# A change to a kernel

A Trainium2 kernel in raw Bass. Each change is traced through the code before it is run; then its result is given, and at the end why.

## The inputs

The reference program's inputs, by name, type and shape:

~~~text
L0_attn_x: float32 [4, 512, 128]
L0_attn_Wq: float32 [128, 128]
L0_attn_bq: float32 [128]
L0_attn_Wk: float32 [128, 128]
L0_attn_bk: float32 [128]
L0_attn_Wv: float32 [128, 256]
L0_attn_bv: float32 [256]
L0_attn_Wg: float32 [128, 256]
L0_attn_bg: float32 [256]
L0_attn_Wo: float32 [256, 128]
L0_attn_bo: float32 [128]
L0_ffn_wqkv: float32 [2, 128, 1536]
L0_ffn_q_scale: float32 [2, 64]
L0_ffn_k_scale: float32 [2, 64]
L0_ffn_wo: float32 [2, 512, 128]
L0_ffn_ln_g: float32 [2, 128]
L0_ffn_ln_b: float32 [2, 128]
L0_ffn_w1: float32 [2, 128, 682]
L0_ffn_b1: float32 [2, 682]
L0_ffn_w2: float32 [2, 341, 128]
L0_ffn_b2: float32 [2, 128]
L1_attn_Wk: float32 [128, 128]
L1_attn_Wq: float32 [128, 128]
L1_attn_Wv: float32 [128, 128]
L1_attn_Wo: float32 [128, 128]
L1_attn_bo: float32 [128]
L1_attn_kln_g: float32 [8]
L1_attn_kln_b: float32 [8]
L1_attn_qln_g: float32 [8]
L1_attn_qln_b: float32 [8]
L1_ffn_w1_w: float32 [512, 128]
L1_ffn_w1_s: float32 [512]
L1_ffn_w2_w: float32 [512, 128]
L1_ffn_w2_s: float32 [512]
L1_ffn_h1_w: float32 [512, 512]
L1_ffn_h1_s: float32 [512]
L1_ffn_h2_w: float32 [512, 512]
L1_ffn_h2_s: float32 [512]
L1_ffn_w3_w: float32 [128, 512]
L1_ffn_w3_s: float32 [128]
~~~

## The kernel

This version passes the check below. Parts that the changes do not touch are left out, as marked.

~~~python
from contextlib import ExitStack
import concourse.bass as bass
from concourse import mybir
ALU = mybir.AluOpType
ACT = mybir.ActivationFunctionType
F32 = mybir.dt.float32
F32R = mybir.dt.float32r
I32 = mybir.dt.int32
BF16 = mybir.dt.bfloat16
AX = mybir.AxisListType.X
P = 128
S = 512
NT = 4
G = 8
D = 128
# ... lines 16 to 22 left out
    at, out = 0, {}
# ... lines 24 to 34 left out
ROWS, ROWS_WIDTH = offsets(
    [("bvg1", 512), ("bo1", D), ("b2_0", D), ("b2_1", D), ("bo3", D), ("s3", D),
     ("g3", 256), ("b3", 256), ("qs0", 256), ("qs1", 256)])
CONSTS, CONSTS_WIDTH = offsets(
# ... lines 39 to 45 stand in the diff
def build(nc, x, wts, rows, consts, out):
    with ExitStack() as ctx:
        def sb(name, shape, dt=F32):
            return ctx.enter_context(nc.sbuf_tensor(name, shape, dt))
        def sem(name):
            return ctx.enter_context(nc.semaphore(name))
        W = sb("weights", [P, WEIGHTS_WIDTH])
        R = sb("rowconsts", [P, ROWS_WIDTH])
        C = sb("consts_sb", [P, CONSTS_WIDTH])
        xM = sb("x_tokens", [P, G, D])
        xi = sb("x_inner", [P, G, D])
        hT = sb("x_features", [P, 2, S + 1])
# ... lines 58 to 63 stand in the diff
        vareps = sb("vareps", [P, 4])
        rstd = sb("rstd", [P, 4])
        qS = sb("q_strips", [P, 2, S], F32R)
        qS2 = sb("q_strips_shifted", [P, 2, S], F32R)
        kS = sb("k_strips", [P, 3, S], F32R)
        later_bf = sb("later_bf", [P, P], BF16)
        gb3 = sb("gain_bias3", [P, 512])
        neg3 = sb("negmax3", [P, 16], F32R)
# ... lines 72 to 84 left out
        def c_(name):
            a, n = CONSTS[name]
            return C[:, a:a + n]
        ident = c_("ident")
# ... lines 89 to 109 left out
        qx1 = [a1[n].rearrange("p (c s) -> p c s", c=4) for n in ("qx", "scaled")]
        x_in = a1["PT"][:, 0:G * D].rearrange("p (g d) -> p g d", g=G)
        PT1 = a1["PT"].rearrange("p (i h d) -> p i h d", i=2, h=H1)
# ... lines 113 to 119 stand in the diff
        straight2 = a2["qk"][:, 2048:3072]
        swapped2 = a2["qk"][:, 3072:4096]
        gel2 = a2["qk"][:, 0:1024].rearrange("p (i d) -> p i d", i=2)
        hh2 = a2["qk"][:, 1024:4096].rearrange("p (b k s) -> p b k s", b=2, k=3)
        qT2 = a2["qT"].rearrange("p (i m d) -> p i m d", i=2, m=4)
        sm2 = a2["sm"].rearrange("p (i h j) -> p i h j", i=2, h=H2)
        PT2 = a2["PT"].rearrange("p (i h j) -> p i h j", i=2, h=H2)
        vA2 = a2["vA"].rearrange("p (i h d) -> p i h d", i=4, h=H2)
        vS2 = a2["vS"].rearrange("p (i h d) -> p i h d", i=4, h=H2)
        o2 = a2["o"].rearrange("p (i h d) -> p i h d", i=2, h=H2)
        oT2 = a2["oT"].rearrange("p (i m d) -> p i m d", i=2, m=4)
        hn2 = a2["hn"].rearrange("p (i d) -> p i d", i=2)
# ... lines 132 to 153 left out
        banks = ctx.enter_context(nc.psum_tensor("bank", [P, 8 * 512], F32))
# ... lines 155 to 167 left out
        EARLY, BETWEEN, RESULTS, ENDING = range(4)
        cleared = {when: [] for when in (EARLY, BETWEEN, RESULTS, ENDING)}
        def counter(name, when=EARLY):
            s = sem(name)
            cleared[when].append(s)
            return s
# ... lines 174 to 179 left out
        pe_xT, xT_ready = counter("pe_xT", BETWEEN), counter("xT_ready", BETWEEN)
        var_ready, rstd_ready = counter("var_ready", ENDING), counter("rstd_ready", ENDING)
        xM_ready = counter("xM_ready", BETWEEN)
        (pe_qk1, qk1_scaled, qkT_ready, pe_vg, gate_pre, gate_ready, pe_kM, kM_ready, ones_ready, pads1_ready,
         xb1_ready, qx_ready, pe_sc, PT1_ready, pe_o1, oE_ready, pe_back, pe_kv, state_ready, on_ready, gvar_ready,
         grstd_ready, cg_ready, y_ready, pe_yT, yT_ready, pe_wo1, z1_ready) = (counter(n) for n in (
             "pe_qk1", "qk1_scaled", "qkT_ready", "pe_vg", "gate_pre", "gate_ready", "pe_kM", "kM_ready",
             "ones_ready", "pads1_ready", "xb1_ready", "qx_ready", "pe_sc", "PT1_ready", "pe_o1", "oE_ready",
             "pe_back", "pe_kv", "state_ready", "on_ready", "gvar_ready", "grstd_ready", "cg_ready", "y_ready", "pe_yT", "yT_ready",
# ... lines 189 to 201 stand in the diff
         pe_B, E_ready, pe_V, oS_ready, pe_oS, oN_ready, pe_oN, oNT_ready, pe_wo3, z3_ready) = (counter(n) for n in (
             "strips_blank", "centred3", "pe_qkv3", "cen3_ready", "sq3_ready", "ss3_read", "v3_ready", "scaled3",
             "affine3", "affine_step", "strips_ready", "pe_qS", "pe_kS", "qS_ready", "kS_ready", "pe_A", "mx_ready",
             "negmax_ready", "pe_qS2", "qS2_ready", "pe_B", "E_ready", "pe_V", "oS_ready", "pe_oS", "oN_ready",
             "pe_oN", "oNT_ready", "pe_wo3", "z3_ready"))
        xb3_ready = counter("xb3_ready")
        hi_placed = counter("hi_placed")
        kept3 = counter("kept3")
        shifted3 = counter("shifted3")
# ... lines 211 to 216 left out
        def take(pe, key, until, bank=None):
            if bank is None:
                bank = turn[0] % 7
                turn[0] += 1
            for s, v in last[bank] or []:
                pe.wait_ge(s, v)
            last[bank] = until
            place[key] = bank
            return psum[bank]
        def held(key):
            return psum[place[key]]
        def hn_seen(n):
            l, g = divmod(n, G)
            return (2 + G) * l + 2 + g + 1
# ... lines 231 to 278 left out
        SECOND_AT = (3, 0)
        LN1, LN2, LN3, LN4 = 0, 8, 32, 40
# ... lines 281 to 287 stand in the diff
        block = ctx.enter_context(nc.Block())
        @block.tensor
        def _(pe):
            def transposes(bank, sources, n=None):
                for i, src in enumerate(sources):
                    mm = pe.transpose(bank[:, i * P:(i + 1) * P], src, ident)
                return mm
            def features(c, b, ready, count, bank=None, src=xM):
                bank = take(pe, ("xT", c), [(xT_ready, c + 1)], bank=bank)
                pe.wait_ge(ready, count)
                transposes(bank, [src[:, 4 * b + t, :] for t in range(NT)]).then_inc(pe_xT, 1)
# ... lines 299 to 302 left out
            def project_heads(g):
# ... lines 304 to 306 left out
                for k in range(2):
                    mm = pe.matmul(bank[:, 0:P], yT1[:, g % 2, k * P:(k + 1) * P],
                                   w_("wo1")[:, k * P:(k + 1) * P], start=(k == 0), stop=(k == 1))
                mm.then_inc(pe_wo1, 1)
            def retention():
# ... lines 312 to 319 left out
                def values_gates(b):
                    pe.wait_ge(centred1, CENTRED1)
                    for t in range(NT):
                        g = 4 * b + t
                        bank = take(pe, ("vg", g), [(gate_pre, g + 1)], bank=BANK1["vg"][g])
                        pe.matmul(bank[:], hT[:, b, tile(t)], w_("vg1"), start=True, stop=True).then_inc(pe_vg, 1)
# ... lines 326 to 329 left out
                def scores(g):
# ... lines 331 to 333 left out
                    for r in range(4):
                        bank = take(pe, ("sc", g, r), [(PT1_ready, 4 * g + r + 1)], bank=r)
                        rows = slice(32 * r, 32 * r + 32)
                        pe.matmul(bank[:].rearrange("p (c q) -> p c q", c=4), kT1[rows, b, t * P:(t + 1) * P],
                                  qx1[b][rows, :, t * P:(t + 1) * P], start=True, stop=True).then_inc(pe_sc, 1)
                def outputs(g):
# ... lines 340 to 349 left out
                    for r in range(4):
                        pe.wait_ge(PT1_ready, 4 * g + r + 1)
                        for c in range(4):
                            mm = pe.matmul(bank[32 * c:32 * c + 32, r * P:(r + 1) * P], v1[:, g, 4 * r + c, :],
                                           PT1[:, g % 2, 4 * r + c, :], start=(t == 0 and r == 0), stop=(r == 3),
                                           skip_group_check=True)
# ... lines 356 to 384 left out
            def window_layer(l):
                src = xM if l == 0 else xi
                def window_features(b):
# ... lines 388 to 393 left out
                    transposes(bank, [src[:, 4 * b + j, :] for j in range(NT)]).then_inc(pe_hT, 1)
                for s in range(G + 5):
# ... lines 396 to 401 left out
                    if g < G:
# ... lines 403 to 409 left out
                        project(n, 1, "k", pe_k, (swapped_ready, 2 * n + 2))
                        if n < 2:
# ... lines 412 to 426 stand in the diff
                        project(n, 2, "v", pe_v, (vA_ready, n + 1))
                        if n < 2:
# ... lines 429 to 442 left out
                    if 0 <= g < G:
                        n = G * l + g
                        pe.wait_ge(o_ready, 2 * n + 2)
                        bank = take(pe, ("oT", n), [(oT_ready, n + 1)], bank=BANK2["oT"])
                        transposes(bank, [o2[:, g % 2, 2 * i:2 * i + 2, :].rearrange("p h d -> p (h d)")
                                          for i in range(4)]).then_inc(pe_oT, 1)
# ... lines 449 to 456 left out
                    if 0 <= g < G:
# ... lines 458 to 460 left out
                        first = 0 if g % NT == 0 else 1
                        if n == 0:
                            pe.wait_ge(tables_ready, 1)
# ... lines 464 to 472 stand in the diff
                                for w in range(2):
                                    mm = pe.matmul(bank[64 * w:64 * w + 64, m * P:(m + 1) * P],
                                                   qT2[rows, g % 2, m, 64 * w:64 * w + 64],
                                                   kk2[rows, g % 2, m, 64 * w:64 * w + P],
                                                   start=False, stop=True, skip_group_check=True)
                                if m == 3:
                                    mm.then_inc(pe_S, 1)
                    g = s - 3
                    if 0 <= g < G:
                        n = G * l + g
                        bank = take(pe, ("wo2", n), [(xa_ready, n + 1)], bank=BANK2["wo2"])
                        pe.wait_ge(oT_ready, n + 1)
                        for k in range(4):
                            mm = pe.matmul(bank[:, 0:P], oT2[:, g % 2, k, :],
                                           w_(f"wo2_{l}")[:, k * P:(k + 1) * P], start=(k == 0), stop=(k == 3))
                        mm.then_inc(pe_wo2, 1)
                    g = s - 2
                    if 0 <= g < G:
                        n = G * l + g
                        pe.wait_ge(vA_ready, n + 1)
                        pe.wait_ge(vS_landed[n % 4], vS_count[n])
                        for c in range(2):
                            pe.wait_ge(PT2_ready, 2 * n + c + 1)
                            bank = take(pe, ("O", n, c), [(o_ready, 2 * n + c + 1)], bank=BANK2["O"][c])
                            for i in range(4):
                                h = 4 * c + i
                                for w, v in ((0, vS2), (1, vA2)):
                                    mm = pe.matmul(bank[64 * w:64 * w + 64, 65 * i:65 * i + 65],
                                                   PT2[:, g % 2, h, 64 * w:64 * w + 64], v[:, n % 4, h, :],
                                                   start=True, stop=True)
                            mm.then_inc(pe_O, 1)
# ... lines 504 to 511 left out
            def narrowed(l, b):
                pe.wait_ge(hh_ready, 3 * (2 * l + b) + 3)
                for t in range(NT):
# ... lines 515 to 519 left out
                    for kb, K in enumerate(KB):
                        mm = pe.matmul(bank[:, at:at + P], hh2[0:K, b, kb, t * P:(t + 1) * P],
# ... lines 522 to 530 left out
            def normed(l, g):
# ... lines 532 to 537 left out
                mm = pe.transpose(held(("hT", i))[:, t * P:(t + 1) * P], hn2[:, g % 2, :], ident)
                mm.then_inc(pe_hT, 1)
            def causal():
# ... lines 541 to 576 left out
                def first_pass(fills):
                    for f in fills:
# ... lines 579 to 583 left out
                        for n in range(2):
                            rows = slice(64 * p + 32 * n, 64 * p + 32 * n + 32)
                            for t, at in A_GROUPS[group]:
                                pe.matmul(psum[2 * i + n][:, at:at + (t + 1) * P], qS[rows, u % 2, t * P:(t + 1) * P],
                                          kS[rows, u % 3, 0:(t + 1) * P], start=(at == 0), stop=False,
                                          skip_group_check=True)
# ... lines 590 to 730 left out
        def _(dve):
# ... lines 732 to 742 left out
            def norm_apply(k, dst, src):
                dve.wait_ge(rstd_ready, k + 1)
                return dve.tensor_scalar(dst, src, meanvar[:, k % 4, 0:1], rstd[:, k % 4:k % 4 + 1],
                                         ALU.subtract, ALU.mult)
# ... lines 747 to 829 left out
                    link(dve.tensor_reduce(a1["ss"], sq1[:], AX, ALU.add))
                    if g >= 2:
                        dve.wait_ge(grstd_ready, g - 1)
                    dve.tensor_scalar(gvar1[:, g % 2, :], a1["ss"], 1.0 / V1, EPS, ALU.mult, ALU.add)\
# ... lines 834 to 851 left out
            def gated_hidden(l, b, kb):
                i, K = 3 * (2 * l + b) + kb, KB[kb]
                dve.wait_ge(gel_ready, i + 1)
                dve.wait_ge(pe_wa, i + 1)
                dve.scalar_tensor_tensor(out=hh2[0:K, b, kb, :], in0=held(("wa", i))[0:K, :],
                                         scalar=w_(f"b1_{l}")[0:K, kb:kb + 1], in1=gel2[0:K, i % 2, :],
                                         op0=ALU.add, op1=ALU.mult).then_inc(hh_ready, 1)
            def window_layer(l):
                src = xM if l == 0 else xi
                if l == 0:
                    dve.wait_ge(tables_ready, 1)
                else:
                    centre_weights()
# ... lines 865 to 885 stand in the diff
                        t = g % NT
                        if n < 3:
# ... lines 888 to 900 left out
                        for i, name in enumerate("qk"):
# ... lines 902 to 908 left out
                            dve.tensor_tensor(swap[:, :, 32:64], raw[:, :, 0:32],
                                              table2[:, l, 1, t, i:i + 1, 32:64].to_broadcast([P, H2, 32]),
                                              ALU.mult).then_inc(swapped_ready, 1)
                        if n == 0:
                            gated(G - 1)
                        if g in FIRST_TILES:
                            dve.wait_ge(swapped_ready, 2 * n + 2)
                            dve.tensor_tensor(straight2, straight2, swapped2, ALU.add).then_inc(rot_ready, 1)
# ... lines 917 to 920 left out
                            for half, done in ((1, qn_ready), (0, q_ready)):
                                at = slice(512 * half, 512 * half + 512)
                                ins = dve.tensor_tensor(qk2[:, g % 2, at].rearrange("p (h d) -> p h d", d=D2),
                                                        straight2[:, at].rearrange("p (h d) -> p h d", d=D2),
                                                        rn2[:, g % 2, H2 * half:H2 * half + H2].unsqueeze(2)
# ... lines 926 to 931 stand in the diff
                        if n:
                            dve.wait_ge(P_ready, 2 * n)
                        for c in range(2):
                            dve.wait_ge(pe_S, 2 * n + c + 1)
                            scores = held(("S", n, c))[:].rearrange("p (h j) -> p h j", h=4)
                            dve.tensor_reduce(a2["nb"][:, 4 * c:4 * c + 4], scores, AX, ALU.max, negate=True)\
                                .then_inc(shift_ready, 1)
                    g = s - 3
                    if 0 <= g < G:
                        n = G * l + g
                        dve.wait_ge(pe_wo2, n + 1)
                        dve.tensor_tensor(xi[:, g, :], held(("wo2", n))[:, 0:P], src[:, g, :], ALU.add)\
                            .then_inc(xa_ready, 1)
                    g = s - 2
                    if 0 <= g < G:
                        n = G * l + g
                        if n >= 2:
                            dve.wait_ge(pe_oT, n - 1)
                        for c in range(2):
                            dve.wait_ge(pe_O, 2 * n + c + 1)
                            o = held(("O", n, c))[:, 0:260].rearrange("p (h d) -> p h d", h=4)
                            rs = a2["rs"][:, 4 * c:4 * c + 4].unsqueeze(2)
                            link(dve.reciprocal(rs, o[:, :, D2:D2 + 1]))
                            dve.tensor_tensor(o2[:, g % 2, 4 * c:4 * c + 4, :], o[:, :, 0:D2],
                                              rs.to_broadcast([P, 4, D2]), ALU.mult).then_inc(o_ready, 1)
# ... lines 957 to 965 left out
            def fed_normed(g):
                norm_apply(LN2 + 2 * G + g, xM[:, g, :], xi[:, g, :]).then_inc(xM_ready, 1)
            def fed_forward(l, b):
                dve.wait_ge(xb2_ready, 2 * l + b + 1)
                for t in range(NT):
# ... lines 971 to 978 left out
                    dve.tensor_tensor(xi[:, g, :], fed, xi[:, g, :], ALU.add).then_inc(xf_ready, 1)
# ... lines 980 to 987 left out
                link(dve.tensor_reduce(a2["rn"], qk, AX, ALU.add))
                link(dve.tensor_scalar(mean, mean, 1.0 / D3, None, ALU.mult))
                dve.tensor_tensor(qk, qk, mean.to_broadcast([P, 32, D3]), ALU.subtract).then_inc(centred3, 1)
            def causal():
                def stats3(g):
                    dve.wait_ge(sq3_ready, g + 1)
                    ss = a3["ss"]
# ... lines 995 to 997 left out
                def roots():
                    v, y = a3["z"][:, 0:128], a3["rs"]
                    half, t = a3["z"][:, 128:256], a3["t"]
# ... lines 1001 to 1008 left out
                def scale(g):
                    dve.wait_ge(cen3_ready, g + 1)
                    n, flat = cen3[:, g % NT], cen3[:, g % NT].rearrange("p h d -> p (h d)")
                    ins = dve.tensor_tensor(n, n, rs3[:, g % NT, :].unsqueeze(2).to_broadcast([P, 32, D3]), ALU.mult)
# ... lines 1013 to 1026 left out
                def maxima(f):
                    u, group, p = fill_of(f)
                    dve.wait_ge(pe_A, f + 1)
                    scores = pair_view(place["A", f])
                    for t, at in A_GROUPS[group]:
                        ins = dve.tensor_reduce(mx3[:, u % 2, t, 2 * p:2 * p + 2], scores[:, :, at:at + (t + 1) * P],
                                                AX, ALU.max)
                    ins.then_inc(mx_ready, 1)
                def negated(u):
                    b, quad = divmod(u, 4)
                    dve.wait_ge(mx_ready, NF * (u + 1))
                    mx = mx3[:, u % 2]
# ... lines 1039 to 1146 left out
        def _(act):
            def evac(dst, src):
                return act.activation(dst, src, ACT.Copy)
            def features(c, b):
                act.wait_ge(pe_xT, c + 1)
                evac(hT[:, b, 1:S + 1], held(("xT", c))[:]).then_inc(xT_ready, 1)
# ... lines 1153 to 1157 left out
            def retention():
# ... lines 1159 to 1166 left out
                def expand(b):
                    act.wait_ge(qkT_ready, 4 if b else 1)
                    act.wait_ge(consts_loaded[1], 16)
                    for c in range(4):
                        ins = act.activation(qx1[b][:, c, :], qT1[:, b, :], ACT.Copy, scale=c_("headmask")[:, c:c + 1])
                    ins.then_inc(qx_ready, 1)
# ... lines 1173 to 1188 left out
            def window_layer(l):
                def window_features(b):
                    i = 4 * l + b
# ... lines 1192 to 1198 stand in the diff
                    if g < G:
                        n = G * l + g
                        if g == 0:
# ... lines 1202 to 1211 left out
                        if n >= 4:
                            act.wait_ge(pe_O, 2 * (n - 2))
                        evac(vA2[:, n % 4, :, 0:D2], held(("v", n))[:].rearrange("p (h d) -> p h d", h=H2))\
                            .then_inc(vA_ready, 1)
# ... lines 1216 to 1218 left out
                    if 0 <= g < G:
                        n = G * l + g
                        act.wait_ge(pe_kT, n + 1)
                        src = held(("kT", n))[:].rearrange("p (m d) -> p m d", m=4)
                        if n:
                            act.wait_ge(pe_S, 2 * n)
                        ins = evac(kk2[:, g % 2, :, 64:192], src)
                        if g % NT < NT - 1:
                            ins = evac(kk2[:, (g + 1) % 2, :, 0:64], src[:, :, 64:P])
                        ins.then_inc(kk_ready, 1)
# ... lines 1229 to 1231 left out
                        evac(qT2[:, g % 2].rearrange("p m d -> p (m d)"), held(("qT", n))[:]).then_inc(qT_ready, 1)
                    g = s - 3
                    if 0 <= g < G:
                        n = G * l + g
                        act.wait_ge(pe_oT, n + 1)
                        if n >= 2:
                            act.wait_ge(pe_wo2, n - 1)
                        evac(oT2[:, g % 2].rearrange("p m d -> p (m d)"), held(("oT", n))[:]).then_inc(oT_ready, 1)
                    g = s - 2
                    if 0 <= g < G:
                        n = G * l + g
                        if n >= 2:
                            act.wait_ge(pe_O, 2 * (n - 1))
                        for c in range(2):
# ... lines 1246 to 1251 stand in the diff
                        if n >= 2:
                            act.wait_ge(pe_PT, 2 * (n - 1))
                        for c in range(2):
                            act.wait_ge(shift_ready, 2 * n + c + 1)
                            for m in range(4):
                                h = 2 * m + c
# ... lines 1258 to 1264 stand in the diff
                act.wait_ge(pe_hT, (2 + G) * l + 2 + NT * (b + 1))
                act.activation(hT[:, b, 1:S + 1], held(("hT", i))[:], ACT.Identity,
                               bias=w_(f"ln2_{l}")[:, 1:2], scale=w_(f"ln2_{l}")[:, 0:1]).then_inc(hT_ready, 1)
            def gelu(l, b, kb):
                i, K = 3 * (2 * l + b) + kb, KB[kb]
                act.wait_ge(pe_wg, i + 1)
                if i >= 2:
                    act.wait_ge(hh_ready, i - 1)
# ... lines 1273 to 1279 stand in the diff
            def causal():
                def projected(g):
# ... lines 1282 to 1302 left out
                def gather(b):
                    act.wait_ge(pe_oN, b + 1)
                    evac(hT[:, b, 1:S + 1], held(("oN", b))[:]).then_inc(oNT_ready, 1)
# ... lines 1306 to 1367 left out
            def hidden(i):
# ... lines 1369 to 1371 left out
                act.activation(silu4[:, i % 2, :], held(("f1", i))[:], ACT.Silu,
                               scale=w_("s4")[:, i % 4:i % 4 + 1]).then_inc(silu_ready, 1)
            def mlp():
                def wide(name, dst, done, ready, at, b, ks):
                    for k in ks:
                        i = 4 * b + k
                        act.wait_ge(done, i + 1)
                        act.activation(dst[:, b, k, :], held((name, i))[:], ACT.Gelu,
                                       scale=w_("s4")[:, at + k:at + k + 1]).then_inc(ready, 1)
# ... lines 1381 to 1402 left out
        def _(pool):
            def root(k):
                pool.wait_ge(var_ready, k + 1)
                pool.tensor_tensor(rstd[:, k % 4:k % 4 + 1], vareps[:, k % 4:k % 4 + 1], neghalf[:], ALU.pow)\
                    .then_inc(rstd_ready, 1)
            def tables():
                pool.wait_ge(consts_loaded[2], 16)
                pool.wait_ge(rows_loaded[1], 16)
# ... lines 1411 to 1416 stand in the diff
                for l in range(2):
                    gains = r_(f"qs{l}").rearrange("p (k d) -> p k d", k=4)
                    for k in range(4):
                        ins = pool.tensor_tensor(table2[:, l, k % 2, :, k // 2, :], rot2[:, k, :, :],
                                                gains[:, k:k + 1, :].to_broadcast([P, NT, D2]), ALU.mult)
                ins.then_inc(tables_ready, 1)
            def retention():
# ... lines 1424 to 1428 left out
                for b in range(2):
# ... lines 1430 to 1433 left out
                    for side, dst in ((0, qT1), (1, kT1)):
                        pool.wait_ge(qk1_scaled, 4 * b + 2 * side + 2)
                        pool.tensor_tensor(dst[:, b, :], scaled1[:, 2 * side, :], scaled1[:, 2 * side + 1, :],
                                           ALU.add).then_inc(qkT_ready, 1)
                tables()
                for s in range(G):
# ... lines 1440 to 1442 left out
                    if g < G:
# ... lines 1444 to 1451 left out
                        pool.tensor_tensor(grstd1[:, g % 2, :], gvar1[:, g % 2, :],
                                           neghalf[:].to_broadcast([P, H1]), ALU.pow).then_inc(grstd_ready, 1)
                    if s >= 3 and s - 3 < G:
                        root(LN1 + s - 3)
            def pads():
                pool.wait_ge(pe_o1, G)
                pool.memset(kk2[:, 0, :, 0:64], 0.0)
                pool.memset(vS2[:], 0.0)
                pool.drain().then_inc(settle, 1)
                pool.memset(vS2[:, :, :, D2:D2 + 1], 1.0)
                pool.memset(vA2[:, :, :, D2:D2 + 1], 1.0)
                pool.drain().then_inc(pads_ready, 1)
            def window_layer(l):
# ... lines 1465 to 1472 stand in the diff
                            blank_keys_queries()
                    if l == 1 and s == G + 2:
                        blank_values()
                    g = s
                    if g < G:
                        n = G * l + g
                        pool.wait_ge(ss_ready, n + 1)
                        pool.tensor_tensor(rn2[:, g % 2, :], ss2[:, g % 2, :], neghalf[:].to_broadcast([P, 16]),
                                           ALU.pow).then_inc(rn_ready, 1)
                        if g not in FIRST_TILES:
                            pool.wait_ge(rn_ready, n + 1)
                            for half, rotated, done, seen in ((1, rot_ready, qn_ready, pe_kT),
                                                              (0, q_rotated, q_ready, pe_qT)):
                                at = slice(512 * half, 512 * half + 512)
                                pool.wait_ge(swapped_ready, 2 * n + 1 + half)
                                pool.tensor_tensor(straight2[:, at], straight2[:, at], swapped2[:, at], ALU.add)\
# ... lines 1489 to 1491 left out
                                    pool.wait_ge(seen, n - 1)
                                pool.tensor_tensor(qk2[:, g % 2, at].rearrange("p (h d) -> p h d", d=D2),
# ... lines 1494 to 1503 stand in the diff
                if l == 0:
                    ins.then_inc(xb2_ready, 1)
                else:
                    ins.then_inc(pool_step, 1)
                    pool.wait_ge(pool_step, b + 1)
                    pool.tensor_tensor(xi[:, half, :], xi[:, half, :], xM[:, half, :], ALU.add).then_inc(xb2_ready, 1)
            def blank_keys_queries():
                pool.wait_ge(pe_O, 4 * G)
# ... lines 1512 to 1514 left out
            def blank_values():
                pool.wait_ge(pe_oT, 2 * G)
# ... lines 1517 to 1524 left out
            def causal():
                def affine(g):
                    pool.wait_ge(scaled3, g - 1)
                    flat = cen3[:, g % NT].rearrange("p h d -> p (h d)")
                    pool.tensor_tensor(flat, flat, gb3[:, 0:256], ALU.mult).then_inc(affine_step, 1)
                    pool.wait_ge(affine_step, g - 1)
                    pool.tensor_tensor(flat, flat, gb3[:, 256:512], ALU.add).then_inc(shifted3, 1)
                def keep(f):
                    u, group, p = fill_of(f)
                    pool.wait_ge(E_ready, f + 1)
                    for t, at in B_GROUPS[group]:
                        diagonal = PT3[group][:, 2 * p:2 * p + 2, at:at + P]
                        ins = pool.affine_select(out=diagonal, in_=diagonal, pattern=[[0, 2], [1, P]],
                                                 compare_op=ALU.is_ge, fill=0.0, base=0, channel_multiplier=-1)
                    ins.then_inc(kept3, 1)
# ... lines 1540 to 1560 left out
            with pool.Fori(0, 2) as it:
# ... lines 1562 to 1568 left out
                pool.tensor_tensor(w3s, w_("w3").rearrange("p (c d) -> p c d", c=4),
                                   r_("s3").unsqueeze(1).to_broadcast([P, 4, D]), ALU.mult).then_inc(w3s_ready, 1)
                for g in range(G):
                    root(LN4 + g)
# ... lines 1573 to 1578 stand in the diff
            sp.dma_start(arena[:, STAGING:STAGING + MASKS_WIDTH], consts[:, CONSTS_WIDTH:]).then_inc(masks_loaded, 16)
            sp.dma_start(R[:, 0:ROW_CUTS[1]], rows[:, 0:ROW_CUTS[1]].to_broadcast([P, ROW_CUTS[1]]))\
                .then_inc(rows_loaded[0], 16)
            sp.dma_start(W[:, WEIGHT_CUTS[1]:WEIGHT_CUTS[2]], wts[:, WEIGHT_CUTS[1]:WEIGHT_CUTS[2]]).then_inc(loaded[1], 16)
            sp.wait_ge(x_first[1], 16)
            sp.wait_ge(loaded[0], 16)
            sp.wait_ge(consts_loaded[1], 16)
            sp.dma_start(C[:, CONST_CUTS[2]:CONST_CUTS[3]], consts[:, CONST_CUTS[2]:CONST_CUTS[3]])\
                .then_inc(consts_loaded[2], 16)
            sp.dma_start(R[:, ROW_CUTS[1]:], rows[:, ROW_CUTS[1]:].to_broadcast([P, ROWS_WIDTH - ROW_CUTS[1]]))\
                .then_inc(rows_loaded[1], 16)
            for i in range(2, 5):
                sp.dma_start(W[:, WEIGHT_CUTS[i]:WEIGHT_CUTS[i + 1]], wts[:, WEIGHT_CUTS[i]:WEIGHT_CUTS[i + 1]])\
                    .then_inc(loaded[i], 16)
            sp.sem_inc(xi_free)
# ... lines 1594 to 1610 stand in the diff
                sp.wait_ge(rstd_ready, LN3 + G)
                for s in cleared[EARLY]:
                    sp.sem_clear(s)
                for b in range(2):
                    sp.dma_start(x_in[:, 4 * b:4 * b + 4, :], x[2 + b].rearrange("(t p) d -> p t d", p=P))\
                        .then_inc(x_first[b], 16)
                for g in range(G):
                    b, t = divmod(g, NT)
                    if g == NT:
                        for s in cleared[BETWEEN]:
                            sp.sem_clear(s)
                    sp.wait_ge(out_ready, g + 1)
                    sp.dma_start(out[2 * it + b].rearrange("(t p) d -> p t d", p=P)[:, t, :], xi[:, g, :])\
                        .then_inc(stored, 16)
                    if g == NT:
                        for s in cleared[RESULTS]:
                            sp.sem_clear(s)
                sp.wait_ge(arrived, 4 * (it + 1))
                sp.sem_inc(settle)
                for s in cleared[ENDING]:
                    sp.sem_clear(s)
                sp.drain().then_inc(go, 1)
                sp.wait_ge(stored, 16 * G)
                sp.sem_clear(stored)
                sp.sem_inc(xi_free)
            for b in range(2):
                sp.wait_ge(x_first[b], 16)
def _layout(inp):
# ... lines 1639 to 1647 left out
    def cols(*vs):
# ... lines 1649 to 1677 left out
    rows = np.ascontiguousarray(np.concatenate([r[n] for n in ROWS])[None, :])
# ... lines 1679 to 1700 left out
    half = np.arange(0, D2, 2, dtype=f32)
# ... lines 1702 to 1704 left out
    base = (half + 0.4 * D2) / (1.4 * D2)
    scale = base[None, :].astype(np.float64) ** ((pos - S // 2) / float(WIN // 2))[:, None]
    scale = np.concatenate([scale, scale], 1)
    sgn = np.where(np.arange(D2) < D2 // 2, -1.0, 1.0)
    tabs = [np.cos(fr) * scale * 8.0, np.sin(fr) * sgn * scale * 8.0, np.cos(fr) / scale, np.sin(fr) * sgn / scale]
    c["rot2"] = np.stack([t.reshape(NT, P, D2).transpose(1, 0, 2) for t in tabs], 1)
    q_, k_ = i[:, None] % WIN, i[None, :]
    allowed = (k_ >= q_) & (k_ <= q_ + WIN)
# ... lines 1713 to 1719 stand in the diff
def kernel(**inputs):
    import concourse.bacc as bacc
    from concourse.bass_utils import run_bass_kernel_spmd
# ... lines 1723 to 1729 left out
~~~

## The check

Each version is built for the chip and then run in the instruction-level simulator with its race detector on. The run must end, and the outputs must be finite and agree with the reference within bounds. A version can fail by a data race, a semaphore race, a deadlock, NaN or inf, wrong values, a read of memory that it has not written, or a refusal by the build. The simulator fills memory that was never written with NaN and refuses most reads of bytes that still belong to an earlier tile.

## Change 1, to the kernel above

~~~diff
--- before.py
+++ after.py
@@ -39,7 +39,7 @@
     [("ident", 128), ("rot1", 4 * S), ("headmask", 4), ("statemask", H1 * (V1 + 1)), ("chunkdecay", 1),
      ("causal1", 128), ("band_first", 128), ("band", 128),
      ("rot2", NT * 4 * D2),
-     ("shift", 128), ("carry", 128)])
+     ("carry", 128)])
 MASKS_WIDTH = P
 CONST_CUTS = [0, CONSTS["rot1"][0], CONSTS["band_first"][0], CONSTS_WIDTH]
 ROW_CUTS = [0, ROWS["b2_0"][0], ROWS_WIDTH]
@@ -58,6 +58,7 @@
         table2 = sb("rotary2", [P, 2, 2, NT, 2, D2])
         band_bf = sb("band_bf", [P, 2, P], BF16)
         ident_bf = sb("ident_bf", [P, P], BF16)
+        twin_bf = sb("twin_bf", [P, P], BF16)
         neghalf = sb("neghalf", [P, 1])
         stats = sb("bn", [P, 12])
         meanvar = sb("meanvar", [P, 4, 2])
@@ -113,7 +114,7 @@
         VA = H2 * (D2 + 1)
         a2 = carve([("kk", 2 * 4 * 192), ("sq", 1024), ("qT", 2 * S), ("gap", 512), ("qk", 4096), ("sm", 2 * 1024),
                     ("PT", 2 * 1024), ("vA", 4 * VA), ("vS", 4 * VA), ("o", 1024), ("oT", 1024), ("hn", 256),
-                    ("ss", 32), ("rn", 32), ("mx", 8), ("rs", 8), ("nb", 8)])
+                    ("ss", 32), ("rn", 32), ("mx", 8), ("rs", 8), ("nb", 8), ("nm", 2)])
         kk2 = a2["kk"].rearrange("p (i m j) -> p i m j", i=2, m=4)
         sq2 = a2["sq"]
         qk2 = a2["qk"][:, 0:2048].rearrange("p (i d) -> p i d", i=2)
@@ -189,13 +190,15 @@
              "pe_wo1", "z1_ready"))
         (pads_ready, pe_hT, hT_ready, pe_q, pe_k, pe_v, sq_ready, ss_ready, rn_ready, qn_ready, swapped_ready,
          rot_ready, q_rotated, q_ready, pe_qT, pe_kT, qT_ready, kk_ready, vA_ready, pe_S, shift_ready, P_ready, pe_PT,
-         PT2_ready, pe_O, o_ready, pe_oT, oT_ready, pe_wo2, xa_ready, pe_hs, hs_kept, hn_ready, pe_wg, pe_wa, gel_ready,
+         PT2_ready, pe_O, o_ready, pe_oT, oT_ready, pe_wo2, xa_ready, hn_ready, pe_wg, pe_wa, gel_ready,
          hh_ready, xb2_ready, pe_w2, xf_ready) = (counter(n) for n in (
              "pads_ready", "pe_hT", "hT_ready", "pe_q", "pe_k", "pe_v", "sq_ready", "ss_ready", "rn_ready",
              "qn_ready", "swapped_ready", "rot_ready", "q_rotated", "q_ready", "pe_qT", "pe_kT", "qT_ready", "kk_ready", "vA_ready",
              "pe_S", "shift_ready", "P_ready", "pe_PT", "PT2_ready", "pe_O", "o_ready", "pe_oT",
-             "oT_ready", "pe_wo2", "xa_ready", "pe_hs", "hs_kept", "hn_ready", "pe_wg", "pe_wa", "gel_ready", "hh_ready",
+             "oT_ready", "pe_wo2", "xa_ready", "hn_ready", "pe_wg", "pe_wa", "gel_ready", "hh_ready",
              "xb2_ready", "pe_w2", "xf_ready"))
+        nm_ready = counter("nm_ready")
+        hs_landed = [counter(f"hs_landed{i}") for i in range(2)]
         vS_landed = [counter(f"vS_landed{i}") for i in range(4)]
         (strips_blank, centred3, pe_qkv3, cen3_ready, sq3_ready, ss3_read, v3_ready, scaled3, affine3, affine_step,
          strips_ready, pe_qS, pe_kS, qS_ready, kS_ready, pe_A, mx_ready, negmax_ready, pe_qS2, qS2_ready,
@@ -281,7 +284,7 @@
         BANK1 = {"xT": (4, 5), "qk1": (0, 1, 2, 3), "vg": (4, 5, 6, 7, 5, 6, 7, 4), "kM": (4, 5), "oT1": 4, "o1": 5,
                  "kv": 6, "yT": 6, "wo1": 7}
         CENTRED1 = 6
-        BANK2 = {"hT": 3, "q": 0, "k": 1, "v": 2, "hs": 3, "qT": 4, "kT": 5, "oT": 3, "PT": (6, 2), "S": (4, 5),
+        BANK2 = {"hT": 3, "q": 0, "k": 1, "v": 2, "qT": 4, "kT": 5, "oT": 3, "PT": (6, 2), "S": (4, 5),
                  "wo2": 3, "O": (6, 2)}
         def tile(t):
             return slice(1 + t * P, 1 + (t + 1) * P)
@@ -412,15 +415,6 @@
                             gathered(G - 2 + n)
                         if n == G:
                             narrowed(0, 1)
-                    g = s - 4
-                    if 0 <= g < G:
-                        n = G * l + g
-                        pe.wait_ge(xa_ready, n + 1)
-                        bank = take(pe, ("hs", n), [(hs_kept, n + 1)], bank=BANK2["hs"])
-                        mm = pe.matmul(bank[:, 0:64], c_("shift"), xi[:, g, 64:P], start=True, stop=(g % NT == 0))
-                        if g % NT:
-                            mm = pe.matmul(bank[:, 0:64], c_("carry"), xi[:, g - 1, 64:P], start=False, stop=True)
-                        mm.then_inc(pe_hs, 1)
                     g = s
                     if g < G:
                         n = G * l + g
@@ -464,9 +458,14 @@
                             pe.wait_ge(pads_ready, 1)
                         for c in range(2):
                             bank = take(pe, ("S", n, c), [(P_ready, 2 * n + c + 1)], bank=BANK2["S"][c])
-                            pe.matmul(bank[:].rearrange("p (h j) -> p h j", h=4), ident_bf[:],
-                                      band_bf[:, first:first + 1, :].to_broadcast([P, 4, P]),
-                                      start=True, stop=False, skip_group_check=True)
+                            scores = bank[:].rearrange("p (h j) -> p h j", h=4)
+                            if first == 0:
+                                pe.matmul(scores, ident_bf[:], band_bf[:, 0:1, :].to_broadcast([P, 4, P]),
+                                          start=True, stop=False, skip_group_check=True)
+                            else:
+                                rows = slice(64 * c, 64 * c + 64)
+                                pe.matmul(scores, twin_bf[rows, :], band_bf[rows, 1:2, :].to_broadcast([64, 4, P]),
+                                          start=True, stop=False, skip_group_check=True)
                         for m in range(4):
                             for half in range(2):
                                 rows, bank = slice(64 * half, 64 * half + 64), held(("S", n, half))
@@ -865,21 +864,15 @@
                 first = LN2 + G * l
                 def shifted_stats(g):
                     n = G * l + g
-                    dve.wait_ge(pe_hs, n + 1)
-                    if n >= 2:
-                        dve.wait_ge(pe_hT, hn_seen(n - 2))
-                    dve.tensor_copy(hn2[:, g % 2, 64:P], held(("hs", n))[:, 0:64]).then_inc(hs_kept, 1)
-                    dve.wait_ge(hs_kept, n + 1)
+                    dve.wait_ge(hs_landed[n % 2], 32 * (n // 2 + 1))
                     dve.wait_ge(xa_ready, n + 1)
                     norm_stats(first + g, [xi[:, g, 0:64], hn2[:, g % 2, 64:P]])
-                def shifted_normed(g):
-                    norm_apply(first + g, hn2[:, g % 2, 0:64], xi[:, g, 0:64])
-                    norm_apply(first + g, hn2[:, g % 2, 64:P], hn2[:, g % 2, 64:P]).then_inc(hn_ready, 1)
+                def shifted_mean(g):
+                    k = first + g
+                    dve.wait_ge(rstd_ready, k + 1)
+                    dve.tensor_scalar(a2["nm"][:, g % 2:g % 2 + 1], meanvar[:, k % 4, 0:1], rstd[:, k % 4:k % 4 + 1], -1.0,
+                                      ALU.mult, ALU.mult).then_inc(nm_ready, 1)
                 for s in range(G + 5):
-                    if s >= 5:
-                        shifted_normed(s - 5)
-                    if 4 <= s < G + 4:
-                        shifted_stats(s - 4)
                     g = s
                     if g < G:
                         n = G * l + g
@@ -926,6 +919,10 @@
                                                         .to_broadcast([P, H2, D2]), ALU.mult)
                                 ins.then_inc(done, 1)
                             dve.sem_inc(q_rotated)
+                    if s >= 5:
+                        shifted_mean(s - 5)
+                    if 4 <= s < G + 4:
+                        shifted_stats(s - 4)
                     g = s - 1
                     if 0 <= g < G:
                         n = G * l + g
@@ -1192,7 +1189,14 @@
                     act.wait_ge(pe_hT, (2 + G) * l + b + 1)
                     evac(hT[0:64, b, 0:S], held(("hT", i))[0:64, :])
                     evac(hT[64:P, b, 1:S + 1], held(("hT", i))[64:P, :]).then_inc(hT_ready, 1)
-                for s in range(G + 3):
+                def shifted_normed(g):
+                    n, k = G * l + g, LN2 + G * l + g
+                    act.wait_ge(nm_ready, n + 1)
+                    for half, src in ((slice(0, 64), xi[:, g, 0:64]), (slice(64, P), hn2[:, g % 2, 64:P])):
+                        ins = act.activation(hn2[:, g % 2, half], src, ACT.Identity, bias=a2["nm"][:, g % 2:g % 2 + 1],
+                                             scale=rstd[:, k % 4:k % 4 + 1])
+                    ins.then_inc(hn_ready, 1)
+                for s in range(G + 5):
                     if s == G + 1:
                         normed_features(l, 0)
                     g = s
@@ -1246,6 +1250,8 @@
                             act.wait_ge(pe_PT, 2 * n + c + 1)
                             evac(PT2[:, g % 2, 4 * c:4 * c + 4, :].rearrange("p h j -> p (h j)"),
                                  held(("PT", n, c))[:]).then_inc(PT2_ready, 1)
+                    if s >= 5:
+                        shifted_normed(s - 5)
                     g = s - 1
                     if 0 <= g < G:
                         n = G * l + g
@@ -1258,7 +1264,7 @@
                                 ins = act.activation(sm2[:, g % 2, h, :], held(("S", n, c))[:, m * P:(m + 1) * P],
                                                      ACT.Exp, bias=a2["nb"][:, 4 * c + m:4 * c + m + 1], scale=1.0)
                             ins.then_inc(P_ready, 1)
-                    if s > G:
+                    if G < s < G + 4:
                         gelu(l, 0, s - G - 1)
             def normed_features(l, b):
                 i = 4 * l + 2 + b
@@ -1273,7 +1279,6 @@
                 act.activation(gel2[0:K, i % 2, :], held(("wg", i))[0:K, :], ACT.Gelu,
                                bias=w_(f"b1_{l}")[0:K, 3 + kb:4 + kb], scale=1.0).then_inc(gel_ready, 1)
             def gelu_layer(l):
-                gelu(l, 0, 2)
                 normed_features(l, 1)
                 for kb in range(3):
                     gelu(l, 1, kb)
@@ -1411,6 +1416,8 @@
                 for dst, name in ((band_bf[:, 0, :], "band_first"), (band_bf[:, 1, :], "band"),
                                   (ident_bf[:], "ident")):
                     pool.tensor_copy(dst, c_(name))
+                for cols in (slice(0, 64), slice(64, P)):
+                    pool.tensor_tensor(twin_bf[:, cols], c_("ident")[:, 0:64], c_("ident")[:, 64:P], ALU.add)
                 first, last = ROWS["g3"][0], ROWS["b3"][0] + 256
                 pool.tensor_scalar(gb3[:], R[:, first:last], float(D) ** -0.25, None, ALU.mult)
                 rot2 = c_("rot2").rearrange("p (k t d) -> p k t d", k=4, t=NT)
@@ -1465,8 +1472,6 @@
                 for s in range(G + 4):
                     if l == 0 and s < 3:
                         root(LN1 + G - 3 + s)
-                    if s >= 4:
-                        root(LN2 + G * l + s - 4)
                     if s == G + 1:
                         half_biased(l, 0)
                         if l == 1:
@@ -1494,10 +1499,11 @@
                                                    straight2[:, at].rearrange("p (h d) -> p h d", d=D2),
                                                    rn2[:, g % 2, H2 * half:H2 * half + H2].unsqueeze(2)
                                                    .to_broadcast([P, H2, D2]), ALU.mult).then_inc(done, 1)
+                    if s >= 4:
+                        root(LN2 + G * l + s - 4)
             def half_biased(l, b):
                 half = slice(NT * b, NT * b + NT)
                 pool.wait_ge(rows_loaded[1], 16)
-                pool.wait_ge(pe_hs, G * l + NT * (b + 1))
                 pool.wait_ge(hn_ready, G * l + NT * (b + 1))
                 ins = pool.tensor_tensor(xi[:, half, :], xi[:, half, :],
                                          r_(f"b2_{l}").unsqueeze(1).to_broadcast([P, NT, D]), ALU.add)
@@ -1573,6 +1579,14 @@
                 pair_end(pool, it)
         @block.sync
         def _(sp):
+            def one_later(l, g):
+                n = G * l + g
+                sp.wait_ge(xa_ready, n + 1)
+                if n >= 2:
+                    sp.wait_ge(pe_hT, hn_seen(n - 2))
+                ahead = xi[P - 1:P, g - 1, 64:P] if g % NT else c_("carry")[0:1, 0:64]
+                sp.dma_start(hn2[1:P, g % 2, 64:P], xi[0:P - 1, g, 64:P]).then_inc(hs_landed[n % 2], 16)
+                sp.dma_start(hn2[0:1, g % 2, 64:P], ahead).then_inc(hs_landed[n % 2], 16)
             sp.dma_start(C[:, 0:CONST_CUTS[1]], consts[:, 0:CONST_CUTS[1]]).then_inc(consts_loaded[0], 16)
             for b in range(2):
                 sp.dma_start(x_in[:, 4 * b:4 * b + 4, :], x[b].rearrange("(t p) d -> p t d", p=P)).then_inc(x_first[b], 16)
@@ -1594,17 +1608,21 @@
             with sp.Fori(0, 2) as it:
                 sp.wait_ge(pads_ready, 1)
                 for l in range(2):
-                    for g in range(G):
-                        n = G * l + g
-                        sp.wait_ge(vA_ready, n + 1)
-                        if n >= 4:
-                            sp.wait_ge(pe_O, 2 * (n - 3))
-                        sp.dma_start(vS2[64:P, n % 4, :, :], vA2[0:64, n % 4, :, :]).then_inc(vS_landed[n % 4], 16)
-                        if g % NT < NT - 1:
-                            if n >= 3:
-                                sp.wait_ge(pe_O, 2 * (n - 2))
-                            sp.dma_start(vS2[0:64, (n + 1) % 4, :, :], vA2[64:P, n % 4, :, :])\
-                                .then_inc(vS_landed[(n + 1) % 4], 16)
+                    for s in range(G + 3):
+                        if s < G:
+                            g = s
+                            n = G * l + g
+                            sp.wait_ge(vA_ready, n + 1)
+                            if n >= 4:
+                                sp.wait_ge(pe_O, 2 * (n - 3))
+                            sp.dma_start(vS2[64:P, n % 4, :, :], vA2[0:64, n % 4, :, :]).then_inc(vS_landed[n % 4], 16)
+                            if g % NT < NT - 1:
+                                if n >= 3:
+                                    sp.wait_ge(pe_O, 2 * (n - 2))
+                                sp.dma_start(vS2[0:64, (n + 1) % 4, :, :], vA2[64:P, n % 4, :, :])\
+                                    .then_inc(vS_landed[(n + 1) % 4], 16)
+                        if s >= 3:
+                            one_later(l, s - 3)
                 sp.wait_ge(pe_h2, 1)
                 sp.wait_ge(h1_ready, 1)
                 sp.wait_ge(h0_ready, 5)
@@ -1713,7 +1731,6 @@
     c["band"] = np.where(allowed, 0.0, -1e30)
     c["band_first"] = np.where(allowed & ((i[:, None] >= WIN) | (k_ >= WIN)), 0.0, -1e30)
     later = np.where(i[None, :] > i[:, None], -1e30, 0.0)
-    c["shift"] = i[None, :] == i[:, None] + 1
     c["carry"] = (i[:, None] == P - 1) & (i[None, :] == 0)
     consts = np.ascontiguousarray(np.concatenate([c[n].reshape(P, -1) for n in CONSTS] + [later], 1).astype(f32))
     return {"x": np.ascontiguousarray(f["L0_attn_x"]), "wts": wts, "rows": rows, "consts": consts}
~~~

### Trace

**Step 1: the hunks.**
- `CONSTS`/`_layout`: "shift" dropped; "carry" stays in the third constant cut.
- `twin_bf`, [128,128] BF16, is new.
- `a2` gains `nm`, two columns at its end.
- Semaphores: `pe_hs`, `hs_kept` go; `nm_ready`, `hs_landed[0..1]` come.
- `BANK2`: "hs" (bank 3) goes, with the PE shift/carry matmuls.
- Band matmul: 64 rows of `twin_bf` when `first` is 1.
- DVE: the `hn2` copy and both `norm_apply` calls go; `shifted_mean` added; mean and stats moved after the `g = s` block.
- ACT: `shifted_normed` added, loop to G+5, `gelu(l, 0, 2)` moved to s = 11.
- Pool: builds `twin_bf`; root moved to the end of the stage; the `pe_hs` wait goes.
- SP: `one_later` issues two DMAs per g, at stage g+3.

**Step 2: constants.** Does a reader of "shift" remain? The only printed user is the deleted matmul, and the array line goes with its name. `c_("carry")[0:1, 0:64]` is row 0 of a matrix that is 1 only at (127, 0), so it gives 64 zeros, right for g = 0 and 4. It is loaded under `consts_loaded[2]`, and SP does not wait on that directly. SP waits `xa_ready` 1, behind S(0), behind `pe.wait_ge(tables_ready, 1)`, behind `pool.wait_ge(consts_loaded[2], 16)`. The chain orders it.

**Step 3: band product.** `twin_bf[p, j]` is 1 where p mod 64 equals j mod 64. With rows 64c..64c+63, output q receives `band[64c + q%64]`. The mask uses `q_ = i % WIN`; does WIN equal 64? The windows of 64 in qT2 and kk2 say so, thus both halves of band agree and q gets its own row. Both operands start on partition 0 or 64, K = 64, N = 512, bf16.

Row tiles: different row tiles may not write one bank together, as the Trainium skill's PSUM page warns. c = 0 uses rows 0-63 into bank 4; c = 1 rows 64-127 into bank 5. The following score matmuls use `rows = slice(64 * half, ...)` with `held(("S", n, half))`, the same pairing. `start=True` writes all 128 partitions, so all four quadrants of the bank are cleared before accumulation. The full-height path stays for g = 0, 4.

Who writes `twin_bf`? Pool, two adds of SBUF fp32 halves into BF16, before the instruction that increments `tables_ready`, alongside `band_bf`. Each Pool core works on its own partitions in order, so the last instruction's completion covers these. The values 0 and 1 are exact.

**Step 4: DMA shift.** `hn2[1:P, g%2, 64:P]` from `xi[0:P-1, g, 64:P]`: 127 by 64 on both sides; `hn2[0:1]` from `xi[127, g-1]`. This equals shift plus carry. Destinations are disjoint. Semaphores: n = 0 sends 32 on `hs_landed[0]`, n = 2 makes it 64. DVE waits 32 at n = 0, 64 at n = 2, 256 at n = 14. Could n = 2 help meet the wait for 32? `one_later` for n = 2 waits `hn_seen(0)` = 3 on `pe_hT`, which needs `hn_ready` 1, after DVE's wait. Only the intended increments can meet it. This respects the DMA page's warning on sharing one semaphore, since only the full 32 is awaited. At n = 8, `hn_seen(6)` = 9, still the layer 0 count.

**Step 5: reuse of hn2, nm, rstd.** `hn2` slot 0 is rewritten for g = 2 after PE's transpose of g = 0, by the same wait. ACT's write of columns 0:64 for g = 2 sits behind `nm_ready` 3, root, stats, `hs_landed`, thus behind that transpose. `nm` slot 0 for g = 2 follows the same chain, hence after ACT's read for g = 0. `rstd` slot 0, k = 8, is next written by root(12), after stats(4), after `hn_seen(2)`, after ACT's g = 2. Across layers, k = 16 follows n = 8's DMA, behind n = 6, beyond k = 12 (n = 4). The fed norms from k = 24 come after the hidden products: `gelu(1, 0, 2)` at ACT s = 11 follows `shifted_normed` for g = 4, 5, 6. For k = 23 against 27, `narrowed(1, 0)` and `fed_forward` call sites are left out, so that pair is not closed on the page.

**Step 6: xi.** Between `xa_ready` and `half_biased`, the readers of `xi[:, 0:4]` are now DVE stats, ACT and DMA. `half_biased` overwrites after `hn_ready` 4. ACT's g = 3 follows stats(3), which follows both DMAs of g = 3, including the one reading g = 2. The dropped `pe_hs` wait protected a PE read that no longer exists.

**Step 7: stage order, a middle trip.** DVE s = 6: window block 6, mean(1), stats(2). Mean(1) needs root(1) at Pool s = 5's end, which needs stats(1) at DVE s = 5. Stats(2) needs SP `one_later(2)` at SP stage 5: vA(5) from ACT s = 5, xa(2) from DVE s = 5, and the transpose of g = 0. That transpose needs `hn_ready` 1, from ACT s = 5, whose `nm` is DVE s = 5. No link points to a later DVE s = 6 item if PE normalises g at stage g+5; those lines are left out, though PE's range G + 5 puts g = 7 at s = 12.

First trip: SP stage 3, `one_later(0)`, xa(0) at DVE s = 3; stats(0) at s = 4.

**Step 8: last trips and Pool.** In layer 1, Pool s = 9 waits `pe_O` 32 before root(5). O(7) at PE s = 9 needs PT2 from ACT s = 9, placed ahead of `shifted_normed(4)`, and maxima from DVE s = 8. Normed(3) on PE s = 8 needs root(3), Pool s = 7. Root(4) ran at Pool s = 8's end. Pool s = 10 waits `pe_oT` 16: oT(7) at PE s = 10 needs o(7) from DVE s = 9, past mean(4) and stats(5), both supplied by roots up to 4 and hn g = 3. Neither wait closes a ring.

**Step 9: gelu move.** ACT s = 11 does `gelu(l, 0, 2)` ahead of `shifted_normed(7)` at s = 12. It waits `pe_wg` and `hh_ready` 1. If PE issued the third wg only after normed(7), this would hang. Those PE lines are left out. DVE's side cannot hang on ACT s = 12: stats(7) needs hn g = 5 at ACT s = 10 only. This remains an open residue, not a finding.

**Step 10: bank 3.** Without hs, a take after wo2 waits `xa_ready` through `last`, the true reader. No printed key asks for "hs".

**Step 11: values and operands.** ACT gives `rstd*x - mean*rstd`, the same normalisation. `nm` is mean times rstd times -1, both fp32 [P,1] columns. Bias and scale are SBUF [128,1] operands, which ScalarE allows. `hn2` 64:P in place is elementwise. SBUF adds 256 bytes and loses 512 with "shift"; whether the arena has two more columns rests on unseen sizing.

**Step 12: forecast.** No fault stands on the printed lines. The riskiest new access is SP's DMA into `hn2`, closed by `sp.wait_ge(pe_hT, hn_seen(n - 2))` and DVE's full 32-per-tile wait. The remaining doubts are the unseen PE placement behind the earlier gelu, the k = 23/27 pair, and the arena's end. A pass is the forecast, with a hang as the likeliest alternative.

Verdict before the run: it passes the check (chance of passing: 79 in 100).

### Result

The version passed the check. It also gave the right result on a Trainium2 chip.

## Why change 1 passed

A near version failed with a data race:

~~~text
RaceCondition: Serialization hazard (Pool instruction with Q7 core 4 reading SBUF partitions 64-79 then Pool instruction with Q7 core 0 reading SBUF partitions 64-79): the earlier instruction is Pool instruction #16 and engine Pool is only synchronized with Pool instructions through #10 when the current instruction issues; two Q7 cores both reading, or both writing, the same 16 SBUF partitions at the same time can corrupt data and hang the Pool engine (seen on trn2 hardware). Make the Pool engine wait for the earlier instruction's completion before it issues the current one.
Earlier instruction:
[cut]
~~~

From that version to this one:

~~~diff
--- before.py
+++ after.py
@@ -1417,7 +1417,6 @@
                                   (ident_bf[:], "ident")):
                     pool.tensor_copy(dst, c_(name))
-                for rows in (slice(0, 64), slice(64, P)):
-                    for cols in (slice(0, 64), slice(64, P)):
-                        pool.tensor_copy(twin_bf[rows, cols], c_("ident")[rows, rows])
+                for cols in (slice(0, 64), slice(64, P)):
+                    pool.tensor_tensor(twin_bf[:, cols], c_("ident")[:, 0:64], c_("ident")[:, 64:P], ALU.add)
                 first, last = ROWS["g3"][0], ROWS["b3"][0] + 256
                 pool.tensor_scalar(gb3[:], R[:, first:last], float(D) ** -0.25, None, ALU.mult)
~~~

The riskiest place is the building of `twin_bf` on Pool. No Pool wait is printed between the three full-height `pool.tensor_copy(dst, c_(name))` and the twin instructions, so cores may run ahead of one another.

In a Pool instruction the cores are counted from the operand's start partition. This is the settled rule, and the message shows it: core 4, then core 0, on partitions 64-79.

The near version copied `c_("ident")[rows, rows]`. Its second `rows` starts at 64, so core 0 reads partitions 64-79. The earlier reader, core 4 of Pool instruction #16, is likely one of the full-height copies, since a copy starting at 0 gives core 4 those partitions. The message's text is cut before naming it. Pool was synchronized only through #10.

The passing line is `pool.tensor_tensor(twin_bf[:, cols], c_("ident")[:, 0:64], c_("ident")[:, 64:P], ALU.add)`. Output and both inputs start at partition 0, so core k keeps partitions 16k to 16k+15, as in the neighbouring copies, and needs no wait against them. Adding the two halves still gives 1 exactly where j mod 64 equals p mod 64, so the 64-row band products keep their values. The simulator passed and the chip's result was right. The near version on a chip: not run.

The trace in hindsight. The forecast was right. Step 3 decided it: "Each Pool core works on its own partitions in order" reaches the real risk, but it omits why, namely that every operand there starts at partition 0. So the cause was reached only in part.

Step 9 is false for layer 1: "It waits `pe_wg` and `hh_ready` 1". There i = 3*(2*1+0)+2 = 8, so the wait is for 7; 1 holds for layer 0 only.

Steps 5, 7, 9 and 11 rested partly on left-out lines. The pass settles, for the simulator, the 23/27 pair, the PE placement behind the earlier gelu, and the room for `nm`.

To carry over. When a change adds Pool instructions on a slice of partitions, compare each operand's start partition with those of the Pool instructions before it that have no wait between: a different start hands the same 16 partitions to another core.
